# A change to a kernel

A Trainium2 kernel in raw Bass. Each change is traced through the code before it is run; then its result is given, and at the end why.

## The inputs

The reference program's inputs, by name, type and shape:

~~~text
L0_attn_x: float32 [2, 1024, 128]
L0_attn_Wq: float32 [128, 128]
L0_attn_Wk: float32 [128, 128]
L0_attn_Wv: float32 [128, 128]
L0_attn_Wo: float32 [128, 128]
L0_attn_Wd: float32 [1, 128]
L0_attn_bd: float32 [1]
L0_attn_out_scale: float32 [1]
L0_ffn_routers: float32 [4, 128, 16]
L0_ffn_W1: float32 [16, 128, 512]
L0_ffn_W2: float32 [16, 512, 128]
L1_attn_W_ctrl: float32 [128, 864]
L1_attn_b_ctrl: float32 [864]
L1_attn_W_block: float32 [64, 2, 2]
L1_attn_qconv_w: float32 [128, 4]
L1_attn_kconv_w: float32 [128, 4]
L1_attn_vconv_w: float32 [128, 4]
L1_attn_rms_m_w: float32 [8]
L1_attn_rms_v_w: float32 [128]
L1_attn_W_out: float32 [256, 128]
L1_attn_b_out: float32 [128]
L1_ffn_router_w: float32 [8, 128]
L1_ffn_router_b: float32 [8]
L1_ffn_expert_w: float32 [8, 128, 128]
L1_ffn_expert_b: float32 [8, 128]
~~~

## The kernel

This version passes the check below. Parts that the changes do not touch are left out, as marked.

~~~python
import math
import concourse.bass as bass
from concourse import mybir
from contextlib import ExitStack
F32 = mybir.dt.float32
BF16 = mybir.dt.bfloat16
I32 = mybir.dt.int32
ALU = mybir.AluOpType
ACT = mybir.ActivationFunctionType
AX_X = mybir.AxisListType.X
def build(nc, ins, out):
    x_in = ins["L0_attn_x"]
    B, S, D = x_in.shape
    P = 128
    N = B * S
    NT = N // P
    TB = S // P
# ... lines 18 to 23 left out
    G = 4
    NG = NT // G
# ... lines 26 to 28 left out
    E1 = ins["L1_ffn_expert_w"].shape[0]
    HD = ins["L1_attn_rms_m_w"].shape[0]
    H = D // HD
    K = ins["L1_attn_qconv_w"].shape[1]
    NCTRL = ins["L1_attn_W_ctrl"].shape[1]
    sizes = [D, D // 2, D, D, D, D, H, H, D]
    OFF = [sum(sizes[:n]) for n in range(len(sizes) + 1)]
    HS = 2
    HP = H // HS
    DP = D // HS
    CH = P // HS
    C = N // CH
    NC = S // C
    CB = 512 // C
    SB = 512 // DP
    XN = 2 * HD * HP * HD
    QR = 4
    JP = P // DP
    CG = 4
    NCG = NC // CG
    VL = 16
# ... lines 50 to 72 stand in the diff
    with ExitStack() as ctx:
        def sb(name, shape, dt=F32):
            return ctx.enter_context(nc.sbuf_tensor(name, shape, dt))
        def sem(name):
            return ctx.enter_context(nc.semaphore(name))
        PS = ctx.enter_context(nc.psum_tensor("PS", [P, 8, 512], F32))
        W1s = sb("W1s", [P, E * FF])
        W2s = sb("W2s", [P, E * FC * D])
        xres = sb("xres", [P, NT, D])
        xrow = sb("xrow", [P, NT, XW])
        xcur = xrow[:, :, 0:D]
# ... lines 84 to 92 left out
        ident = sb("ident", [P, P])
# ... lines 94 to 97 left out
        after = sb("after", [P, P])
# ... lines 99 to 117 left out
        mx = sb("mx", [P, NT])
# ... lines 119 to 143 left out
        ebias = ew_raw[:, 0:G, :]
# ... lines 145 to 153 left out
        obias = sb("obias", [P, D])
# ... lines 155 to 158 left out
        wmcol = sb("wmcol", [P, 1])
        wvcol = sb("wvcol", [P, 2])
        wo_m = sb("wo_m", [P, D])
        wo_v = sb("wo_v", [P, 2, D])
        headsel = sb("headsel", [P, H])
        headmean = sb("headmean", [P, H])
        headof = sb("headof", [P, H])
        headin = sb("headin", [P, HP])
        perm = sb("perm", [P, P])
        seqmean = sb("seqmean", [P, B])
        eps_col = sb("eps_col", [P, 1])
        eps_kq = sb("eps_kq", [P, 1])
        ones_row = sb("ones_row", [1, P])
        abraw = sb("abraw", [P, C, 2 * HP])
        ab = sb("ab", [P, C, 2 * HP])
        nstd = wraw[:, :, :].rearrange("p n d -> p (n d)").rearrange("p (n m) -> p n m", n=2)
        pred = ex[:, :, :].rearrange("p t e -> p (t e)")[:, 0:2 * HD * HP].rearrange("p (c h) -> p c h", h=HP)
        scratch = plane_tmp[:, :]
        vprod = wT[:, :, :].rearrange("p n d -> p (n d)")[:, 0:8 * VC].rearrange("p (r i q c) -> p r i q c", r=2, i=2, q=2)
        yprod = scratch[:, 0:4 * VC].rearrange("p (r i c) -> p r i c", r=2, i=2)
# ... lines 179 to 185 stand in the diff
        rev1 = rev[:, E - E1:E]
        U = 2 * S
        u = [W1s[:, n * U:(n + 1) * U] for n in range(4)] + [W2s[:, n * U:(n + 1) * U] for n in range(4)]
# ... lines 189 to 197 left out
        Mt = mpl.rearrange("p r i (t c) -> p r i t c", t=VL)
        Zt = zneg.rearrange("p r (t c) -> p r t c", t=VL)
        Kc = qT[:, :].rearrange("p (t h i) -> p t h i", t=C, h=HP)
        Qc = kT[:, :].rearrange("p (t h i) -> p t h i", t=C, h=HP)
        Vc = vtok[:, :, :].rearrange("p t d -> p (t d)").rearrange("p (t h i) -> p t h i", t=C, h=HP)
# ... lines 203 to 209 left out
        qeffT = u[4].rearrange("p (t c) -> p t c", t=C)
        olocT = swt[:, :, :].rearrange("p b (t c) -> p (b t) c", c=CH)
        PT = qT[:, 0:HD * CH].rearrange("p (i c) -> p i c", i=HD)
# ... lines 213 to 219 stand in the diff
        vT = u[7].rearrange("p (r t) -> p r t", r=2)
        vsq = slotbuf[:, 0:U].rearrange("p (r t) -> p r t", r=2)
        vstd, vinv = mx[:, :].rearrange("p (b t) -> p b t", b=B), first
        scaled = u[6].rearrange("p (n e o) -> p n e o", n=2, e=E1)
        oT = u[2]
        osq = wdec[:, :, :].rearrange("p b t -> p (b t)")
        ostd = ex[:, :, :].rearrange("p t e -> p (t e)")
        oinv = rt[:, :, :].rearrange("p t e -> p (t e)")
        oinvx = u[0]
        mT = u[1]
        selT = abraw[:, :, :].rearrange("p t h -> p (t h)")
# ... lines 231 to 285 left out
        ld_ebias = sem("ld_ebias")
# ... lines 287 to 293 left out
        pd_ev = sem("pd_ev")
# ... lines 295 to 309 left out
        sel_ready = sem("sel_ready")
        selT_mm = sem("selT_mm")
        selT_ev = sem("selT_ev")
# ... lines 313 to 316 left out
        rT_ev = sem("rT_ev")
        trans_mm = sem("trans_mm")
        trans_ev = sem("trans_ev")
        bd_ready = sem("bd_ready")
        s0_ready = sem("s0_ready")
        z_ready = sem("z_ready")
        scan_mm = [sem(f"scan_mm{b}") for b in range(B)]
        s_ready = [sem(f"s_ready{b}") for b in range(B)]
        bds_ready = sem("bds_ready")
        corr_mm = sem("corr_mm")
        y1_mm = sem("y1_mm")
        y1_ev = sem("y1_ev")
        ysum_mm = sem("ysum_mm")
        ysum_ev = sem("ysum_ev")
# ... lines 331 to 337 stand in the diff
        vstd_ready = sem("vstd_ready")
        vinv_ready = sem("vinv_ready")
        vp_mm = sem("vp_mm")
# ... lines 341 to 348 stand in the diff
        oms_mm = sem("oms_mm")
        ostd_ready = sem("ostd_ready")
        oinv_ready = sem("oinv_ready")
        oinvx_ready = sem("oinvx_ready")
        oinv_tr = sem("oinv_tr")
        m_ready = sem("m_ready")
        out_mm = sem("out_mm")
        x3_ready = sem("x3_ready")
        block = ctx.enter_context(nc.Block())
        LD_L1 = 16 * (4 + 2 * 3 + 6 * B + HS * HD + 2 * HS + 3)
# ... lines 359 to 370 left out
        def _(sp):
            for g in range(NG):
                sp.dma_start(xres[:, g * G:(g + 1) * G, :], x_tiles[:, g * G:(g + 1) * G, :]).then_inc(ld_x[g], 16)
# ... lines 374 to 446 left out
        def _(pool):
            seq = [0]
            def step(ins_):
                seq[0] += 1
                ins_.then_inc(pool_seq, 1)
                pool.wait_ge(pool_seq, seq[0])
# ... lines 453 to 532 left out
            def vec_join(m, z, m0, z0, m_out, z_out, n, op):
                for r in range(2):
                    seq[0] += 1
                    pool.tensor_tensor(vprod[:, r, :, :, 0:n], m[:, r, :, :].unsqueeze(2).to_broadcast([P, 2, 2, n]),
                                       m0, ALU.mult).then_inc(pool_seq, 1)
                step(pool.tensor_tensor(yprod[:, :, :, 0:n], m, z0.unsqueeze(1).to_broadcast([P, 2, 2, n]), ALU.mult))
                seq[0] += 1
                pool.tensor_tensor(m_out, vprod[:, :, 0, :, 0:n], vprod[:, :, 1, :, 0:n], ALU.add).then_inc(pool_seq, 1)
                step(pool.tensor_tensor(ysum[:, :, 0:n], yprod[:, :, 0, 0:n], yprod[:, :, 1, 0:n], ALU.add))
                return pool.tensor_tensor(z_out, ysum[:, :, 0:n], z, op)
# ... lines 543 to 545 left out
            def squared_lengths(n):
# ... lines 547 to 550 left out
                pool.tensor_tensor(nstd[:, n, :], sq[:, :, 0], sq[:, :, 1], ALU.add).then_inc(len2_ready, 1)
            pool.wait_ge(sincos, 2)
            step(pool.tensor_tensor(cosp, cosp, cosp, ALU.mult))
            pool.tensor_scalar(cosp, cosp, -2.0, 1.0, ALU.mult, ALU.add).then_inc(cos_ready, 1)
# ... lines 555 to 568 left out
            for t in range(C):
# ... lines 570 to 574 left out
                if t < 4:
# ... lines 576 to 581 left out
                    if t == 3:
                        step(pool.tensor_scalar(Zt[:, :, 0, :], Zt[:, :, 0, :], -1.0, None, ALU.mult))
                elif t < 4 + VSTEPS:
                    for v in range(1 + (t - 4) * (VL - 1) // VSTEPS, 1 + (t - 3) * (VL - 1) // VSTEPS):
# ... lines 586 to 596 stand in the diff
                for b in range(B):
                    pool.wait_ge(s_ready[b], CG * (g + 1) - 1)
                    c0 = b * NC + g * CG
                    pool.tensor_tensor(BDS[:, g % 2, b, :, :].rearrange("p c (j h) -> p (c j) h", h=HP),
# ... lines 601 to 606 stand in the diff
            def step(ins_):
                seq[0] += 1
                ins_.then_inc(dve_seq, 1)
                dve.wait_ge(dve_seq, seq[0])
            def norm_mean(n, g):
                tt = slice(g * G, (g + 1) * G)
                if n == 0:
                    dve.wait_ge(ld_x[g], 16)
                else:
                    dve.wait_ge(ld_tok[g], 16 * L)
                    dve.wait_ge(attn_added, B * (TB // G))
# ... lines 618 to 622 left out
            def norm_var(n, g):
                tt = slice(g * G, (g + 1) * G)
# ... lines 625 to 627 left out
                dve.tensor_scalar(stat[:, 1, tt], stat[:, 1, tt], 1.0 / D, 1e-5, ALU.mult, ALU.add).then_inc(ln_var, 1)
            def norm_scale(n, g):
                tt = slice(g * G, (g + 1) * G)
# ... lines 631 to 646 left out
            def route(l):
# ... lines 648 to 650 left out
                if l == 0:
                    dve.tensor_scalar(ldec[:, 0, :], lg[:, :, E], bd[:, 0:1], None, ALU.add).then_inc(dec_eps, 1)
# ... lines 653 to 817 left out
            def expert_sum(g):
                tt = slice(g * G, (g + 1) * G)
                dve.wait_ge(ysum_mm, (g + 1) * G)
                dve.tensor_tensor(xres[:, tt, :], xres[:, tt, :], PS[:, 6 + g % 2, :].rearrange("p (t d) -> p t d", t=G),
                                  ALU.add).then_inc(ysum_ev, 1)
            def route2():
                dve.tensor_tensor(lg1[:, 0, :, :], bank()[:, 0:NT * E1].rearrange("p (t e) -> p t e", t=NT),
                              rb1[:, :].unsqueeze(1).to_broadcast([P, NT, E1]), ALU.add).then_inc(pd_ev, 1)
                dve.wait_ge(pd_ev, job[0])
# ... lines 827 to 830 left out
            def choose2():
# ... lines 832 to 840 left out
                dve.tensor_tensor(sel[:, :, 0:E1], lg1[:, 0, :, :], wprob[:, :].unsqueeze(2).to_broadcast([P, NT, E1]),
                                  ALU.mult).then_inc(sel_ready, 1)
                dve.wait_ge(sel_ready, 1)
            for t in range(C):
# ... lines 845 to 857 left out
                elif t == ROUTE_AT + 2:
                    choose2()
                elif t in SUM_AT:
                    expert_sum(SUM_AT.index(t))
# ... lines 862 to 864 left out
                dve.tensor_tensor(xn, aX, tmp, ALU.subtract).then_inc(x_new, 1)
                dve.wait_ge(x_new, t + 1)
            def vec_start(k):
# ... lines 868 to 886 stand in the diff
                if n % 2 == 0:
                    step(dve.tensor_tensor(t4, Mt[:, r, i, :, :], y0[:, i, :].unsqueeze(1).to_broadcast([P, VL, VC]), ALU.mult))
                elif i == 0:
                    step(dve.tensor_tensor(Zt[:, r, :, :], Zt[:, r, :, :], t4, ALU.add))
                else:
                    dve.tensor_tensor(vT[:, r, :].rearrange("p (c t) -> p t c", t=VL), Zt[:, r, :, :], t4,
                                      ALU.add).then_inc(v_ready, 1)
                    dve.wait_ge(v_ready, r + 1)
            for k in range(VEARLY):
                vec_start(k)
            dve.wait_ge(trans_ev, 5)
            for b in range(B):
                dve.tensor_tensor(BD[:, 0, b, :, :].rearrange("p c (i h) -> p c i h", h=HP),
# ... lines 900 to 943 stand in the diff
                src = PS[:, half, :].rearrange("p (c t) -> p c t", t=C)
                cc = slice(half * (CH // NG), (half + 1) * (CH // NG))
                dve.tensor_tensor(oT[:, half * 512:(half + 1) * 512].rearrange("p (c t) -> p c t", t=C), src,
                                  olocT[:, :, cc].rearrange("p t c -> p c t"), ALU.add).then_inc(o_ready, 1)
            def lengths(n):
                half = ORDER[n]
                dve.wait_ge(ostd_ready, n + 1)
                dve.reciprocal(oinv[:, half * G * H:(half + 1) * G * H],
                               ostd[:, half * G * H:(half + 1) * G * H]).then_inc(oinv_ready, 1)
            def normed(n):
                half = ORDER[n]
# ... lines 955 to 985 stand in the diff
        @block.scalar
        def _(act):
            def norm_squares(n, g):
                act.wait_ge(centred, n * NG + g + 1)
                act.activation(xT[:, g * 512:(g + 1) * 512].rearrange("p (t d) -> p t d", t=G),
                               xcur[:, g * G:(g + 1) * G, :], ACT.Square).then_inc(squared, 1)
            def norm_roots(n, g):
                tt = slice(g * G, (g + 1) * G)
                act.wait_ge(ln_var, n * NG + g + 1)
                act.activation(stat[:, 2, tt], stat[:, 1, tt], ACT.Sqrt).then_inc(ln_std, 1)
            def tokens_T(l, g):
                act.wait_ge(xt_tr, l * NG + g + 1)
                act.activation(xT[:, g * 512:(g + 1) * 512], PS[:, g % 2, :], ACT.Copy).then_inc(xt_ready, 1)
# ... lines 999 to 1003 left out
            def qkv():
                for n in range(3 * NG):
# ... lines 1006 to 1012 left out
                    act.activation(dst, bank, ACT.Copy).then_inc(qkv_ready, 1)
            def attention(b):
                for j in reversed(range(TB)):
# ... lines 1016 to 1019 left out
                    act.activation(wdec[:, n % 2, 0:w], dist[:, S - w:S], ACT.Exp,
                                   scale=ldec[:, 2, b * TB + j:b * TB + j + 1]).then_inc(decay_w, 1)
                act.wait_ge(ret_mm, (b + 1) * TB)
                for h in range(S // 512):
                    if b:
                        act.wait_ge(proj_mm, b * (TB // G))
                    act.activation(retT[:, h * 512:(h + 1) * 512], PS[:, 4 + h, :], ACT.Copy).then_inc(ret_ev, 1)
            def tile_act(l, i, c):
# ... lines 1028 to 1034 left out
                if c >= 2:
# ... lines 1036 to 1040 left out
                    act.activation(yring[:, r, :], PS[:, 4 + c % 2, 0:D], ACT.Copy,
                                   scale=slot_w[:, r:r + 1]).then_inc(y_ev, 1)
# ... lines 1043 to 1088 left out
            def lengths(n):
                act.wait_ge(len2_ready, n + 1)
                act.activation(nstd[:, n, :], nstd[:, n, :], ACT.Sqrt, bias=eps_kq[:, 0:1]).then_inc(len_ready, 1)
# ... lines 1092 to 1123 left out
            for g in range(NG):
                act.activation(Vc[:, g * SB:(g + 1) * SB, :, :].rearrange("p t h i -> p (t h i)"), bank(), ACT.Copy).then_inc(pa_ev, 1)
            plane(2, zneg[:, 0, :], ACT.Silu)
            plane(3, zneg[:, 1, :], ACT.Silu)
            def reads_evac(g):
# ... lines 1129 to 1131 left out
                tt = slice(g * G, (g + 1) * G)
# ... lines 1133 to 1136 left out
                o.then_inc(rT_ev, 1)
            act.wait_ge(ab_ready, 1)
            act.wait_ge(xstate0, 1)
            def expert_scale(n):
                t = n // 2
                if t >= 2:
                    act.wait_ge(ysum_mm, t - 1)
                act.wait_ge(y1_mm, t + 1)
                act.wait_ge(sel_ready, 1)
                for e in range(n % 2 * (E1 // 2), (n % 2 + 1) * (E1 // 2)):
                    o = act.activation(scaled[:, t % 2, e, :], PS[:, 4 + e // 4, e % 4 * D:(e % 4 + 1) * D], ACT.Copy,
                                       scale=sel[:, t, e:e + 1])
                if n % 2:
                    o.then_inc(y1_ev, 1)
            for t in range(C):
# ... lines 1152 to 1159 left out
                if 2 <= t < 2 + NG:
                    g = t - 2
                    act.wait_ge(gate_mm, g + 1)
                    act.activation(gate[:, g * G:(g + 1) * G, :].rearrange("p t d -> p (t d)"), PS[:, 7, :],
                                   ACT.Sigmoid).then_inc(gate_ev, 1)
                if t == ROUTE_AT + 1:
                    act.wait_ge(sh1, 1)
                    act.activation(lg1[:, 2, :, :], lg1[:, 1, :, :], ACT.Exp).then_inc(ex1, 1)
                for n in HALVES_AT[t]:
# ... lines 1169 to 1175 stand in the diff
            for n in range(2):
                act.wait_ge(trans_mm, 2 + n)
                bank = PS[:, 1 + n, :].rearrange("p (i q c) -> p q i c", q=HS, c=CH)
                for q in range(HS):
                    act.activation(PT[part_rows(q), 4 * n:4 * n + 4, :], bank[part_rows(0), q, :, :], ACT.Copy).then_inc(trans_ev, 1)
            act.wait_ge(trans_mm, 4)
            act.activation(QT.rearrange("p (m j) c -> p j m c", j=JP), PS[:, 0, :].rearrange("p (j m c) -> p j m c", j=JP, c=CH),
# ... lines 1183 to 1189 stand in the diff
                act.wait_ge(vinv_ready, 1)
                g = ORDER[half]
                for t in range(g * G, (g + 1) * G):
# ... lines 1193 to 1217 stand in the diff
                act.activation(osq[:, half * 512:(half + 1) * 512], oT[:, half * 512:(half + 1) * 512],
                               ACT.Square).then_inc(osq_ready, 1)
# ... lines 1220 to 1226 stand in the diff
                act.wait_ge(oinv_ready, n + 1)
# ... lines 1228 to 1245 stand in the diff
                if l % L == 0:
                    pe.wait_ge(layer_x, l // L * NG + g + 1)
                else:
# ... lines 1249 to 1251 left out
                for t in range(G):
                    m = pe.transpose(PS[:, g % 2, t * P:(t + 1) * P], xcur[:, g * G + t, :], ident[:, :])
# ... lines 1254 to 1445 left out
            for t in range(NT):
                m = pe.matmul(o[:, t * E1:(t + 1) * E1], xT[:, t * P:(t + 1) * P], rw1[:, :], start=True, stop=True)
            m.then_inc(pd_mm, 1)
            pe.wait_ge(pa_ev, C_EV)
            def experts(t):
                if t:
                    pe.wait_ge(y1_ev, t)
                for n in range(E1 * D // 512):
                    m = pe.matmul(PS[:, 4 + n, :], xT[:, t * P:(t + 1) * P], ewT[:, n * 512:(n + 1) * 512],
                                  start=True, stop=True)
                m.then_inc(y1_mm, 1)
            def expert_sum(t):
# ... lines 1458 to 1471 stand in the diff
                pe.wait_ge(ysum_ev, NG - 1)
                for m in range(HD // JP):
                    o = pe.transpose(PS[:, 6, m * P:(m + 1) * P],
                                     x[:, HD + m * JP:HD + (m + 1) * JP, :, :].rearrange("p j h i -> p (j h i)"), ident[:, :])
                o.then_inc(trans_mm, 1)
                pe.wait_ge(rT_ev, C // G - 1)
                for n in range(2):
                    for i in range(4):
# ... lines 1480 to 1486 stand in the diff
                        cols = slice(j * 512 // JP, (j + 1) * 512 // JP)
                        o = pe.matmul(PS[part_rows(q), 0, cols], perm[:, j * DP:(j + 1) * DP],
                                      QT0[:, q, :, :].rearrange("p m c -> p (m c)"), start=True, stop=True)
                o.then_inc(trans_mm, 1)
            def reads(t):
                g = t // G
                if t % G == 0 and g >= 4:
                    pe.wait_ge(rT_ev, g - 3)
                pe.wait_ge(r_ready, t + 1)
                for i in range(HD):
                    m = pe.matmul(PS[:, g % 4, (t % G) * P:(t % G + 1) * P],
                                  qX[t % QR].rearrange("p c h i -> p (c h) i")[:, :, i], ident[:, :],
                                  start=(i == 0), stop=(i == HD - 1))
                m.then_inc(rT_mm, 1)
            experts(0)
            for t in range(C):
                if t < NG:
                    if t:
                        pe.wait_ge(gate_ev, t)
                    for n in range(G):
                        tt = t * G + n
                        pe.matmul(PS[:, 7, n * D:(n + 1) * D], xT[:, tt * P:(tt + 1) * P], wc[:, OFF[8]:OFF[9]],
                                  start=True, stop=False)
# ... lines 1510 to 1538 stand in the diff
                    else:
                        pe.wait_ge(bds_last, b + 1)
                ch = b * NC + c
                for q in range(HS):
# ... lines 1543 to 1568 stand in the diff
                    pe.wait_ge(bd_first, B)
                elif c % CG == 0:
                    pe.wait_ge(bd_ready, c // CG)
                for b in range(B):
                    pe.wait_ge(s_ready[b], c)
                    for q in range(HS):
# ... lines 1575 to 1632 stand in the diff
_INS = ["L0_attn_x", "L0_attn_Wq", "L0_attn_Wk", "L0_attn_Wv", "L0_attn_Wo", "L0_attn_Wd", "L0_attn_bd",
        "L0_attn_out_scale", "L0_ffn_routers", "L0_ffn_W1", "L0_ffn_W2", "L1_attn_W_ctrl", "L1_attn_b_ctrl",
        "L1_attn_W_block", "L1_attn_qconv_w", "L1_attn_kconv_w", "L1_attn_vconv_w", "L1_attn_rms_m_w",
# ... lines 1636 to 1657 left out
~~~

## The check

Each version is built for the chip and then run in the instruction-level simulator with its race detector on. The run must end, and the outputs must be finite and agree with the reference within bounds. A version can fail by a data race, a semaphore race, a deadlock, NaN or inf, wrong values, a read of memory that it has not written, or a refusal by the build. The simulator fills memory that was never written with NaN and refuses most reads of bytes that still belong to an earlier tile.

## Change 1, to the kernel above

~~~diff
--- before.py
+++ after.py
@@ -50,23 +50,28 @@
     VC = S // VL
     VP = VC // 2
     ORDER = (0, 2, 1, 3)
-    BIAS_AT = range(1, 1 + NG)
-    VEARLY, VSTART, VPER = 12, 1, 2
+    LAG = 5
+    VQ = VP // 2
+    VEARLY, VPER = 4, 3
+    VFILL = 1 + -(-(VQ - 1 - VEARLY) // VPER)
+    VFINAL = VFILL + 2
+    VADD = VFINAL + 9
+    VSUM, VINV = VADD + 1, VADD + 4
+    VPROJ = VINV + 1
+    READS_AT = NC // 2 + LAG + 1
+    LEN_AT, TURN_AT, PROJ_AT = READS_AT + 2, READS_AT + 5, READS_AT + 7
     ROUTE_AT = 1
     HALVES_AT = [(), (), (), ()] + [(2 * t - 8, 2 * t - 7) for t in range(4, 8)] + [(t,) for t in range(8, C)]
     EXPERTS_AT = {5: 1, 6: 2, 7: 3, 8: 4, **{2 * t - 1: t for t in range(5, NT)}}
     SUMS_AT = {5: 0, 6: 1, 7: 2, **{2 * t + 2: t for t in range(3, NT - 1)}}
-    SELT_AT = 9
+    SELT_AT = 4
     BK_AT = 3
     VSTEPS = C - 8
-    VODD = VSTART + -(-(VP - 1 - VEARLY) // VPER)
-    VFINAL = VODD + 1
-    VSUM, VINV = VFINAL + 10, VFINAL + 12
-    VPROJ = VINV + 1
     U_EV = 4 * NG + 3 * 2
     V_EV = U_EV + 2 * NG
     C_EV = V_EV + 2 * 2
-    assert B * NC * HS == P and B * (D // 2) == P and OFF[-1] == NCTRL and VPROJ + NG < NC
+    assert B * NC * HS == P and B * (D // 2) == P and OFF[-1] == NCTRL
+    assert VPROJ + 2 * NG < NC and PROJ_AT + 1 < NC
     assert D == P and (NS - PRE) % R == 0 and PRE > R
     xs_dram = [nc.dram_tensor(f"sorted_x{l}", [NS * P, XW], F32, kind="Internal") for l in range(L)]
     y_dram = nc.dram_tensor("results", [N + NS * P, D], F32, kind="Internal")
@@ -179,7 +184,9 @@
         ysum = scratch[:, 4 * VC:6 * VC].rearrange("p (r c) -> p r c", r=2)
         mpair = scratch[:, 6 * VC:6 * VC + 4 * VP].rearrange("p (r i c) -> p r i c", r=2, i=2)
         zpair = scratch[:, 8 * VC:8 * VC + 2 * VP].rearrange("p (r c) -> p r c", r=2)
-        yodd = scratch[:, 9 * VC:9 * VC + 2 * VP].rearrange("p (r c) -> p r c", r=2)
+        yfill = scratch[:, 9 * VC:9 * VC + 2 * VP].rearrange("p (r c) -> p r c", r=2)
+        mquad = scratch[:, 10 * VC:10 * VC + 4 * VQ].rearrange("p (r i c) -> p r i c", r=2, i=2)
+        zquad = scratch[:, 11 * VC:11 * VC + 2 * VQ].rearrange("p (r c) -> p r c", r=2)
         y0 = sb("y0", [P, 2, VC])
         lg1 = tcmpbuf[:, :].rearrange("p (n t e) -> p n t e", n=4, e=E1)
         sel = selbuf[:, :].rearrange("p (t e) -> p t e", t=NT)
@@ -213,7 +220,7 @@
         QT = qT[:, HD * CH:2 * HD * CH].rearrange("p (j c) -> p j c", j=HD)
         QT0 = u[2][:, 0:HD * CH].rearrange("p (q m c) -> p q m c", q=HS, c=CH)
         Sall = kT[:, 0:HD * CH].rearrange("p (c j) -> p c j", j=HD)
-        BD = u[0][:, 0:2 * B * CG * DP].rearrange("p (n b c m) -> p n b c m", n=2, b=B, c=CG)
+        BD = u[3][:, U // 2:U // 2 + 2 * B * CG * DP].rearrange("p (n b c m) -> p n b c m", n=2, b=B, c=CG)
         BDS = u[3][:, 0:2 * B * CG * DP].rearrange("p (n b c m) -> p n b c m", n=2, b=B, c=CG)
         gate = u[5].rearrange("p (t d) -> p t d", d=D)
         vproj = u[6].rearrange("p (t d) -> p t d", d=D)
@@ -331,7 +338,6 @@
         o_ready = sem("o_ready")
         planes_ready = sem("planes_ready")
         vec_done = sem("vec_done")
-        y0_ready = sem("y0_ready")
         v_ready = sem("v_ready")
         vsq_ready = sem("vsq_ready")
         vms_mm = sem("vms_mm")
@@ -341,8 +347,8 @@
         vp_ev = sem("vp_ev")
         gate_mm = sem("gate_mm")
         gate_ev = sem("gate_ev")
-        eb_mm = sem("eb_mm")
-        eb_ev = sem("eb_ev")
+        vadd_ready = sem("vadd_ready")
+        xg_ready = sem("xg_ready")
         bd_first = sem("bd_first")
         bds_last = sem("bds_last")
         osq_ready = sem("osq_ready")
@@ -586,11 +592,21 @@
                         vec_step(v)
                 elif t == 4 + VSTEPS:
                     m, z = Mt[:, :, :, VL - 1, :], Zt[:, :, VL - 1, :]
-                    vec_join(m[:, :, :, 1::2], z[:, :, 1::2], m[:, :, :, 0::2], z[:, :, 0::2], mpair, zpair, VP,
+                    step(vec_join(m[:, :, :, 1::2], z[:, :, 1::2], m[:, :, :, 0::2], z[:, :, 0::2], mpair, zpair, VP, ALU.add))
+                elif t == 5 + VSTEPS:
+                    vec_join(mpair[:, :, :, 1::2], zpair[:, :, 1::2], mpair[:, :, :, 0::2], zpair[:, :, 0::2], mquad, zquad, VQ,
                              ALU.add).then_inc(vec_done, 1)
             pool.wait_ge(r_ready, C)
             step(pool.memset(Sall[:, 0:1, :], 0.0))
             pool.memset(Sall[:, NC:NC + 1, :], 0.0).then_inc(s0_ready, 1)
+            def result_base(n):
+                tt = slice(ORDER[n] * G, (ORDER[n] + 1) * G)
+                pool.wait_ge(vp_ev, n + 1)
+                pool.wait_ge(ysum_ev, NG)
+                pool.wait_ge(gate_ev, NG)
+                step(pool.tensor_tensor(vproj[:, tt, :], vproj[:, tt, :], obias[:, :].unsqueeze(1).to_broadcast([P, G, D]), ALU.add))
+                step(pool.tensor_tensor(vproj[:, tt, :], vproj[:, tt, :], gate[:, tt, :], ALU.mult))
+                pool.tensor_tensor(xres[:, tt, :], xres[:, tt, :], vproj[:, tt, :], ALU.add).then_inc(xg_ready, 1)
             for g in range(NCG - 1):
                 if g >= 2:
                     pool.wait_ge(corr_mm, B * CG * (g - 1))
@@ -601,6 +617,8 @@
                                        Sall[:, c0:c0 + CG, :].rearrange("p c j -> p (c j)").unsqueeze(2).to_broadcast([P, CG * HD, HP]),
                                        headin[:, :].unsqueeze(1).to_broadcast([P, CG * HD, HP]),
                                        ALU.mult).then_inc(bds_ready, 1)
+            for n in range(NG):
+                result_base(n)
         @block.vector
         def _(dve):
             seq = [0]
@@ -868,19 +886,21 @@
                 if k == 0:
                     step(dve.memset(y0[:, :, 0], 0.0))
                     dve.wait_ge(vec_done, 1)
-                step(dve.scalar_tensor_tensor(out=y0[:, :, 2 * k + 2], in0=mpair[:, :, 0, k], scalar=y0[:, 0, 2 * k:2 * k + 1],
-                                              in1=zpair[:, :, k], op0=ALU.mult, op1=ALU.add))
-                step(dve.scalar_tensor_tensor(out=y0[:, :, 2 * k + 2], in0=mpair[:, :, 1, k], scalar=y0[:, 1, 2 * k:2 * k + 1],
-                                              in1=y0[:, :, 2 * k + 2], op0=ALU.mult, op1=ALU.add))
-            def vec_odd():
-                m, z = Mt[:, :, :, VL - 1, 0::2], Zt[:, :, VL - 1, 0::2]
+                a, c = 4 * k, 4 * k + 4
+                step(dve.scalar_tensor_tensor(out=y0[:, :, c], in0=mquad[:, :, 0, k], scalar=y0[:, 0, a:a + 1],
+                                              in1=zquad[:, :, k], op0=ALU.mult, op1=ALU.add))
+                step(dve.scalar_tensor_tensor(out=y0[:, :, c], in0=mquad[:, :, 1, k], scalar=y0[:, 1, a:a + 1],
+                                              in1=y0[:, :, c], op0=ALU.mult, op1=ALU.add))
+            def vec_fill(stride):
+                if stride == 4:
+                    n, m, z = VQ, mpair[:, :, :, 0::2], zpair[:, :, 0::2]
+                else:
+                    n, m, z = VP, Mt[:, :, :, VL - 1, 0::2], Zt[:, :, VL - 1, 0::2]
+                to = y0[:, :, stride // 2::stride]
                 for i in range(2):
-                    step(dve.tensor_tensor(yodd, m[:, :, i, :], y0[:, i, 0::2].unsqueeze(1).to_broadcast([P, 2, VP]), ALU.mult))
-                    o = dve.tensor_tensor(y0[:, :, 1::2], yodd, z if i == 0 else y0[:, :, 1::2], ALU.add)
-                    if i == 0:
-                        step(o)
-                o.then_inc(y0_ready, 1)
-                dve.wait_ge(y0_ready, 1)
+                    step(dve.tensor_tensor(yfill[:, :, 0:n], m[:, :, i, :],
+                                           y0[:, i, 0::stride].unsqueeze(1).to_broadcast([P, 2, n]), ALU.mult))
+                    step(dve.tensor_tensor(to, yfill[:, :, 0:n], z if i == 0 else to, ALU.add))
             def vec_final(n):
                 r, i = n // 4, n // 2 % 2
                 t4 = sinp.rearrange("p (t c) -> p t c", t=VL)
@@ -900,44 +920,10 @@
                                   PT[:, :, b * NC:b * NC + CG].rearrange("p i c -> p c i").unsqueeze(3).to_broadcast([P, CG, HD, HP]),
                                   headin[:, :].unsqueeze(1).unsqueeze(1).to_broadcast([P, CG, HD, HP]),
                                   ALU.mult).then_inc(bd_first, 1)
-            def expert_bias(g):
-                tt = slice(g * G, (g + 1) * G)
-                dve.wait_ge(eb_mm, g + 1)
-                dve.tensor_tensor(xres[:, tt, :], xres[:, tt, :], PS[:, g, :].rearrange("p (t d) -> p t d", t=G),
-                                  ALU.add).then_inc(eb_ev, 1)
-                dve.wait_ge(eb_ev, g + 1)
             dve.wait_ge(trans_ev, 6)
             dve.wait_ge(s0_ready, 1)
             for b in range(B):
                 dve.tensor_copy(Sall[:, b * NC + 1, :], QT[:, :, b * NC]).then_inc(s_ready[b], 1)
-            expert_sum(NG - 1)
-            dve.wait_ge(ysum_ev, NG)
-            for c in range(1, NC - 1):
-                for b in range(B):
-                    dve.wait_ge(scan_mm[b], c)
-                    dve.tensor_tensor(Sall[:, b * NC + c + 1, :], PS[:, 4 + b, 0:HD], QT[:, :, b * NC + c],
-                                      ALU.add).then_inc(s_ready[b], 1)
-                if c - 1 in BIAS_AT:
-                    expert_bias(BIAS_AT.index(c - 1))
-                for k in range(VEARLY + VPER * (c - VSTART), VEARLY + VPER * (c - VSTART + 1)):
-                    if VEARLY <= k < VP - 1:
-                        vec_start(k)
-                if c == VODD:
-                    vec_odd()
-                if VFINAL <= c < VFINAL + 8:
-                    vec_final(c - VFINAL)
-                if c == VINV:
-                    dve.wait_ge(vstd_ready, 1)
-                    dve.reciprocal(vinv[:, :], mx[:, :]).then_inc(vinv_ready, 1)
-            g = NCG - 1
-            dve.wait_ge(corr_mm, B * CG * (g - 1))
-            for b in range(B):
-                dve.wait_ge(s_ready[b], NC - 1)
-                c0 = b * NC + g * CG
-                dve.tensor_tensor(BDS[:, g % 2, b, :, :].rearrange("p c (j h) -> p (c j) h", h=HP),
-                                  Sall[:, c0:c0 + CG, :].rearrange("p c j -> p (c j)").unsqueeze(2).to_broadcast([P, CG * HD, HP]),
-                                  headin[:, :].unsqueeze(1).to_broadcast([P, CG * HD, HP]),
-                                  ALU.mult).then_inc(bds_last, 1)
             def reads(n):
                 half = ORDER[n]
                 dve.wait_ge(corr_mm, B * (NC // 2 if half % 2 == 0 else NC))
@@ -955,31 +941,59 @@
                 dve.wait_ge(o_ready, n + 1)
                 dve.wait_ge(oinv_tr, n + 1)
                 cols = slice(half * 512, (half + 1) * 512)
-                dve.scalar_tensor_tensor(out=mT[:, cols], in0=oT[:, cols], scalar=wmcol[:, 0:1], in1=PS[:, 6 + n % 2, :],
+                dve.scalar_tensor_tensor(out=mT[:, cols], in0=oT[:, cols], scalar=wmcol[:, 0:1], in1=PS[:, half, :],
                                          op0=ALU.mult, op1=ALU.mult).then_inc(m_ready, 1)
             def result(n):
                 half = ORDER[n]
                 tt = slice(half * G, (half + 1) * G)
                 dve.wait_ge(out_mm, n + 1)
-                dve.wait_ge(vp_ev, NG)
-                dve.wait_ge(gate_ev, NG)
-                step(dve.tensor_tensor(xcur[:, tt, :], PS[:, half, :].rearrange("p (t d) -> p t d", t=G),
-                                       vproj[:, tt, :], ALU.add))
-                step(dve.tensor_tensor(xcur[:, tt, :], xcur[:, tt, :], gate[:, tt, :], ALU.mult))
+                dve.wait_ge(xg_ready, n + 1)
+                step(dve.tensor_tensor(xcur[:, tt, :], PS[:, half, :].rearrange("p (t d) -> p t d", t=G), gate[:, tt, :], ALU.mult))
                 dve.tensor_tensor(xres[:, tt, :], xres[:, tt, :], xcur[:, tt, :], ALU.add).then_inc(x3_ready, 1)
-            reads(0)
-            reads(1)
-            lengths(0)
+            for c in range(1, NC - 1):
+                for b in range(B):
+                    dve.wait_ge(scan_mm[b], c)
+                    dve.tensor_tensor(Sall[:, b * NC + c + 1, :], PS[:, 4 + b, 0:HD], QT[:, :, b * NC + c],
+                                      ALU.add).then_inc(s_ready[b], 1)
+                for k in range(VEARLY + VPER * (c - 1), VEARLY + VPER * c):
+                    if k < VQ - 1:
+                        vec_start(k)
+                if c == VFILL:
+                    vec_fill(4)
+                    vec_fill(2)
+                elif c == VFILL + 1:
+                    expert_sum(NG - 1)
+                elif VFINAL <= c < VFINAL + 8:
+                    vec_final(c - VFINAL)
+                elif c == VADD:
+                    dve.wait_ge(vsq_ready, 2)
+                    dve.tensor_tensor(vsq[:, 0, :], vsq[:, 0, :], vsq[:, 1, :], ALU.add).then_inc(vadd_ready, 1)
+                elif c == VINV:
+                    dve.wait_ge(vstd_ready, 1)
+                    dve.reciprocal(vinv[:, :], mx[:, :]).then_inc(vinv_ready, 1)
+                for n in range(2):
+                    if c == READS_AT + n:
+                        reads(n)
+                    elif c == LEN_AT + n:
+                        lengths(n)
+                    elif c == TURN_AT + n:
+                        normed(n)
+            g = NCG - 1
+            dve.wait_ge(corr_mm, B * CG * (g - 1))
+            for b in range(B):
+                dve.wait_ge(s_ready[b], NC - 1)
+                c0 = b * NC + g * CG
+                dve.tensor_tensor(BDS[:, g % 2, b, :, :].rearrange("p c (j h) -> p (c j) h", h=HP),
+                                  Sall[:, c0:c0 + CG, :].rearrange("p c j -> p (c j)").unsqueeze(2).to_broadcast([P, CG * HD, HP]),
+                                  headin[:, :].unsqueeze(1).to_broadcast([P, CG * HD, HP]),
+                                  ALU.mult).then_inc(bds_last, 1)
             reads(2)
-            lengths(1)
             reads(3)
-            normed(0)
             lengths(2)
-            normed(1)
             lengths(3)
             result(0)
+            result(1)
             normed(2)
-            result(1)
             normed(3)
             result(2)
             result(3)
@@ -1169,7 +1183,7 @@
                     expert_scale(n)
                 if t == SELT_AT:
                     act.wait_ge(selT_mm, 1)
-                    act.activation(selT, PS[:, 7, :], ACT.Copy).then_inc(selT_ev, 1)
+                    act.activation(selT, PS[:, 6, :], ACT.Copy).then_inc(selT_ev, 1)
             act.wait_ge(trans_mm, 1)
             act.activation(QT0.rearrange("p q m c -> p m q c"), PS[:, 6, :].rearrange("p (m q c) -> p m q c", q=HS, c=CH),
                            ACT.Copy).then_inc(trans_ev, 1)
@@ -1183,7 +1197,6 @@
                            ACT.Copy).then_inc(trans_ev, 1)
             reads_evac(C // G - 1)
             act.wait_ge(trans_ev, 6)
-            VSQ_G = NCG - 1 - NG // 2
             PTb = PT.rearrange("p i (b c) -> p b c i", b=B)
             def vec_proj(half):
                 act.wait_ge(vp_mm, half + 1)
@@ -1193,25 +1206,6 @@
                     o = act.activation(vproj[:, t, :], PS[:, 6 + half % 2, t % G * D:(t % G + 1) * D],
                                        ACT.Copy, scale=vinv[:, t:t + 1])
                 o.then_inc(vp_ev, 1)
-            for g in range(1, NCG):
-                if g >= 2:
-                    for b in range(B):
-                        act.wait_ge(scan_mm[b], CG * (g - 1) - 1)
-                for h in range(HP):
-                    o = act.activation(BD[:, g % 2, :, :, h::HP], PTb[:, :, g * CG:(g + 1) * CG, :],
-                                       ACT.Copy, scale=headin[:, h:h + 1])
-                o.then_inc(bd_ready, 1)
-                if g == VSQ_G:
-                    for r in range(2):
-                        act.wait_ge(v_ready, r + 1)
-                        act.activation(vsq[:, r, :], vT[:, r, :], ACT.Square).then_inc(vsq_ready, 1)
-                    act.wait_ge(vms_mm, 1)
-                    act.activation(vstd[:, :], PS[:, 6, 0:NT].rearrange("p (t b) -> p b t", b=B), ACT.Sqrt,
-                                   bias=eps_col[:, 0:1]).then_inc(vstd_ready, 1)
-                elif g > VSQ_G:
-                    half = 2 * (g - VSQ_G - 1)
-                    vec_proj(half)
-                    vec_proj(half + 1)
             def squares(n):
                 half = ORDER[n]
                 act.wait_ge(o_ready, n + 1)
@@ -1220,7 +1214,7 @@
             def roots(n):
                 half = ORDER[n]
                 act.wait_ge(oms_mm, n + 1)
-                act.activation(ostd[:, half * G * H:(half + 1) * G * H], PS[:, 4 + n % 2, 0:G * H], ACT.Sqrt,
+                act.activation(ostd[:, half * G * H:(half + 1) * G * H], PS[:, half, 0:G * H], ACT.Sqrt,
                                bias=eps_col[:, 0:1]).then_inc(ostd_ready, 1)
             def spread(n):
                 half = ORDER[n]
@@ -1228,18 +1222,45 @@
                 act.activation(oinvx[:, half * 512:(half + 1) * 512].rearrange("p (n j h) -> p n j h", j=HD, h=HP),
                                oinv[:, half * G * H:(half + 1) * G * H].rearrange("p (n h) -> p n h", h=HP)
                                .unsqueeze(2).to_broadcast([P, G * HS, HD, HP]), ACT.Copy).then_inc(oinvx_ready, 1)
+            def blocks(g):
+                if g >= 2:
+                    for b in range(B):
+                        act.wait_ge(scan_mm[b], CG * (g - 1) - 1)
+                for h in range(HP):
+                    o = act.activation(BD[:, g % 2, :, :, h::HP], PTb[:, :, g * CG:(g + 1) * CG, :],
+                                       ACT.Copy, scale=headin[:, h:h + 1])
+                o.then_inc(bd_ready, 1)
+            def vec_square(r):
+                act.wait_ge(v_ready, r + 1)
+                act.activation(vsq[:, r, :], vT[:, r, :], ACT.Square).then_inc(vsq_ready, 1)
+            blocks(1)
+            blocks(2)
+            blocks(3)
+            vec_square(0)
+            blocks(4)
+            vec_square(1)
+            blocks(5)
+            act.wait_ge(vms_mm, 1)
+            act.activation(vstd[:, :], PS[:, 6, 0:NT].rearrange("p (t b) -> p b t", b=B), ACT.Sqrt,
+                           bias=eps_col[:, 0:1]).then_inc(vstd_ready, 1)
+            blocks(6)
+            vec_proj(0)
             squares(0)
+            blocks(7)
+            squares(1)
+            vec_proj(1)
             roots(0)
-            squares(1)
             spread(0)
             roots(1)
-            squares(2)
+            vec_proj(2)
             spread(1)
-            roots(2)
-            squares(3)
-            spread(2)
-            roots(3)
-            spread(3)
+            vec_proj(3)
+            for n in range(2, NG):
+                squares(n)
+            for n in range(2, NG):
+                roots(n)
+            for n in range(2, NG):
+                spread(n)
         @block.tensor
         def _(pe):
             def tokens_T(l, g):
@@ -1458,14 +1479,16 @@
                 pe.wait_ge(y1_ev, t + 1)
                 g, n = t // G, t % G
                 if t == 0:
-                    pe.wait_ge(pd_ev, dj[0])
+                    pe.wait_ge(selT_ev, 1)
+                    pe.wait_ge(ld_ebias, 16 * G)
                 if n == 0 and g >= 2:
                     pe.wait_ge(ysum_ev, g - 1)
                 if n == 0 and g == 1:
-                    pe.wait_ge(selT_ev, 1)
+                    pe.wait_ge(gate_ev, NG)
+                o = PS[:, 6 + g % 2, n * D:(n + 1) * D]
                 for e in range(E1):
-                    m = pe.matmul(PS[:, 6 + g % 2, n * D:(n + 1) * D], ident[:, :], scaled[:, t % 2, e, :], start=(e == 0), stop=(e == E1 - 1))
-                m.then_inc(ysum_mm, 1)
+                    pe.matmul(o, ident[:, :], scaled[:, t % 2, e, :], start=(e == 0), stop=False)
+                pe.matmul(o, selT[:, g * P:(g + 1) * P], ebias[:, n, :], start=False, stop=True).then_inc(ysum_mm, 1)
             def transitions():
                 pe.wait_ge(x_new, C)
                 x = X[C % 2]
@@ -1480,7 +1503,6 @@
                         o = pe.transpose(PS[part_rows(0), 1 + n, i * P:(i + 1) * P],
                                          x.rearrange("p c h i -> p (c h) i")[:, 0:DP, n * 4 + i], ident[:, :])
                     o.then_inc(trans_mm, 1)
-                expert_sum(NT - 1)
                 pe.wait_ge(trans_ev, 1)
                 for q in range(HS):
                     for j in range(JP):
@@ -1510,29 +1532,25 @@
                         m = pe.matmul(PS[:, 7, n * D:(n + 1) * D], ones_row[0:1, :], ogbias[0:1, :],
                                       start=False, stop=True)
                     m.then_inc(gate_mm, 1)
+                if t == SELT_AT:
+                    pe.wait_ge(sel_ready, 1)
+                    pe.wait_ge(pd_ev, dj[0])
+                    for g in range(NG):
+                        m = pe.transpose(PS[:, 6, g * P:(g + 1) * P], sel[:, g * G:(g + 1) * G, :].rearrange("p t e -> p (t e)"),
+                                         ident[:, :])
+                    m.then_inc(selT_mm, 1)
                 if t in EXPERTS_AT:
                     experts(EXPERTS_AT[t])
                 if t in SUMS_AT:
                     expert_sum(SUMS_AT[t])
-                if t == SELT_AT:
-                    pe.wait_ge(gate_ev, NG)
-                    for g in range(NG):
-                        m = pe.transpose(PS[:, 7, g * P:(g + 1) * P], sel[:, g * G:(g + 1) * G, :].rearrange("p t e -> p (t e)"),
-                                         ident[:, :])
-                    m.then_inc(selT_mm, 1)
-                if t == C - 1:
-                    transitions()
-                reads(t)
-            def expert_bias(g):
-                if g == 0:
-                    pe.wait_ge(ld_ebias, 16 * G)
-                    pe.wait_ge(rT_ev, C // G)
-                pe.matmul(PS[:, g, :], selT[:, g * P:(g + 1) * P], ebias.rearrange("p t o -> p (t o)"),
-                          start=True, stop=True).then_inc(eb_mm, 1)
+                if t < C - 1:
+                    reads(t)
+            transitions()
+            expert_sum(NT - 1)
             def correct(b, c):
                 g = c // CG
                 if c == 0 and b == 0:
-                    pe.wait_ge(eb_ev, NG)
+                    pe.wait_ge(rT_ev, C // G)
                 if c % CG == 0:
                     if g < NCG - 1:
                         pe.wait_ge(bds_ready, B * g + b + 1)
@@ -1543,26 +1561,49 @@
                     m = pe.matmul(PS[part_rows(q), ch // CB, (ch % CB) * C:(ch % CB + 1) * C], BDS[part_rows(q), g % 2, b, c % CG, :],
                                   qeffT[part_rows(q), :, ch], start=True, stop=True)
                 m.then_inc(corr_mm, 1)
-            def vec_squares():
-                pe.wait_ge(vsq_ready, 2)
-                for t in range(TB):
-                    for r in range(2):
-                        m = pe.matmul(PS[:, 6, t * B:(t + 1) * B], vsq[:, r, t * P:(t + 1) * P], seqmean[:, :],
-                                      start=(r == 0), stop=(r == 1))
-                m.then_inc(vms_mm, 1)
-            def vec_proj(n):
+            def vec_squares(tiles):
+                pe.wait_ge(vadd_ready, 1)
+                pe.wait_ge(ysum_ev, NG)
+                for t in tiles:
+                    m = pe.matmul(PS[:, 6, t * B:(t + 1) * B], vsq[:, 0, t * P:(t + 1) * P], seqmean[:, :], start=True, stop=True)
+                if t == TB - 1:
+                    m.then_inc(vms_mm, 1)
+            def vec_proj(n, tiles):
                 if n == 0:
                     pe.wait_ge(vstd_ready, 1)
                 if n >= 2:
                     pe.wait_ge(vp_ev, n - 1)
                 b = n % 2
                 half = slice(b * 64, (b + 1) * 64)
-                for t in range(G):
+                for t in tiles:
                     tb = ORDER[n] % 2 * G + t
                     for r in range(2):
                         m = pe.matmul(PS[:, 6 + b, t * D:(t + 1) * D], vT[half, r, tb * P:(tb + 1) * P], wo_v[half, r, :],
                                       start=(r == 0), stop=(r == 1))
-                m.then_inc(vp_mm, 1)
+                if t == G - 1:
+                    m.then_inc(vp_mm, 1)
+            def mean_squares(n):
+                half = ORDER[n]
+                pe.wait_ge(osq_ready, n + 1)
+                for t in range(G):
+                    tt = half * G + t
+                    m = pe.matmul(PS[:, half, t * H:(t + 1) * H], osq[:, tt * P:(tt + 1) * P], headmean[:, :],
+                                  start=True, stop=True)
+                m.then_inc(oms_mm, 1)
+            def turn(n):
+                half = ORDER[n]
+                pe.wait_ge(oinvx_ready, n + 1)
+                for t in range(G):
+                    tt = half * G + t
+                    m = pe.transpose(PS[:, half, t * P:(t + 1) * P], oinvx[:, tt * P:(tt + 1) * P], ident[:, :])
+                m.then_inc(oinv_tr, 1)
+            def project(n):
+                half = ORDER[n]
+                pe.wait_ge(m_ready, n + 1)
+                for t in range(G):
+                    tt = half * G + t
+                    m = pe.matmul(PS[:, half, t * D:(t + 1) * D], mT[:, tt * P:(tt + 1) * P], wo_m[:, :], start=True, stop=True)
+                m.then_inc(out_mm, 1)
             pe.wait_ge(trans_ev, 6)
             for c in range(1, NC - 1):
                 if c == 1:
@@ -1575,58 +1616,28 @@
                         m = pe.matmul(PS[part_rows(q), 4 + b, 0:HD], BD[part_rows(q), (c // CG) % 2, b, c % CG, :],
                                       Sall[part_rows(q), b * NC + c, :], start=True, stop=True)
                     m.then_inc(scan_mm[b], 1)
-                    if c >= 2 * CG:
-                        correct(b, c - 2 * CG)
-                if c in BIAS_AT:
-                    expert_bias(BIAS_AT.index(c))
-                if c == VSUM:
-                    vec_squares()
-                if VPROJ <= c < VPROJ + NG:
-                    vec_proj(c - VPROJ)
-            for c in range(NC - 1 - 2 * CG, NC):
+                    if c >= LAG:
+                        correct(b, c - LAG)
+                if c == 1:
+                    reads(C - 1)
+                if VSUM <= c < VSUM + 2:
+                    vec_squares(range((c - VSUM) * TB // 2, (c - VSUM + 1) * TB // 2))
+                if VPROJ <= c < VPROJ + 2 * NG:
+                    n, k = (c - VPROJ) // 2, (c - VPROJ) % 2
+                    vec_proj(n, range(k * G // 2, (k + 1) * G // 2))
+                for n in range(2):
+                    if c == READS_AT + 1 + n:
+                        mean_squares(n)
+                    elif c == TURN_AT - 1 + n:
+                        turn(n)
+                    elif c == PROJ_AT + n - 1:
+                        project(n)
+            for c in range(NC - 1 - LAG, NC):
                 for b in range(B):
                     correct(b, c)
-            for b in range(B):
-                pe.wait_ge(s_ready[b], NC - 1)
-            def mean_squares(n):
-                half = ORDER[n]
-                pe.wait_ge(osq_ready, n + 1)
-                if n >= 2:
-                    pe.wait_ge(ostd_ready, n - 1)
-                for t in range(G):
-                    tt = half * G + t
-                    m = pe.matmul(PS[:, 4 + n % 2, t * H:(t + 1) * H], osq[:, tt * P:(tt + 1) * P], headmean[:, :],
-                                  start=True, stop=True)
-                m.then_inc(oms_mm, 1)
-            def turn(n):
-                half = ORDER[n]
-                if n == 0:
-                    pe.wait_ge(vp_ev, NG)
-                pe.wait_ge(oinvx_ready, n + 1)
-                if n >= 2:
-                    pe.wait_ge(m_ready, n - 1)
-                for t in range(G):
-                    tt = half * G + t
-                    m = pe.transpose(PS[:, 6 + n % 2, t * P:(t + 1) * P], oinvx[:, tt * P:(tt + 1) * P], ident[:, :])
-                m.then_inc(oinv_tr, 1)
-            def project(n):
-                half = ORDER[n]
-                pe.wait_ge(m_ready, n + 1)
-                for t in range(G):
-                    tt = half * G + t
-                    o = PS[:, half, t * D:(t + 1) * D]
-                    pe.matmul(o, mT[:, tt * P:(tt + 1) * P], wo_m[:, :], start=True, stop=False)
-                    m = pe.matmul(o, ones_row[0:1, :], obias[0:1, :], start=False, stop=True)
-                m.then_inc(out_mm, 1)
-            mean_squares(0)
-            mean_squares(1)
-            turn(0)
             mean_squares(2)
-            turn(1)
-            project(0)
             mean_squares(3)
             turn(2)
-            project(1)
             turn(3)
             project(2)
             project(3)
~~~

### Trace

1. Hunks in order.
- Constants: schedule numbers, SELT_AT 9 to 4, BIAS_AT gone.
- `yfill`, `mquad`, `zquad` in `scratch`.
- `BD` from `u[0]` to the upper half of `u[3]`.
- Semaphores: `y0_ready`, `eb_mm`, `eb_ev` out; `vadd_ready`, `xg_ready` in.
- Pool: second `vec_join`, `result_base`.
- DVE: `vec_start` by fours, `vec_fill`, expert bias removed, reads, lengths and turns inside the scan loop; banks by `half`.
- ACT: `selT` from bank 6, new order of blocks, squares, projections.
- PE: bias matmul in `expert_sum`, `selT` transposes at t=4, `reads(C - 1)` in the scan, correction lag 5, split projections, output stages in banks 0 to 3.

2. Numbers. The input shape [2, 1024, 128] and G=4 give B=2, NT=16, N=2048, S=1024, C=NC=32, TB=8, U=2048, VC=64, VP=32, VQ=16, NCG=8. HD=8 follows from the two groups of four PT rows. Then VFILL=5, VFINAL=7, VADD=16, VSUM=17, VINV=20, VPROJ=21, READS_AT=22, LEN_AT=24, TURN_AT=27, PROJ_AT=29. The asserts read 29 < 32 and 30 < 32.

3. Is every `y0` element written? Early k is 0..3; c=1 gives 4..6, c=2 7..9, c=3 10..12, c=4 13 and 14. Indices 4..60 exist, with 0 from the memset. `vec_fill(4)` makes 2,6..62 from `mpair` evens, `vec_fill(2)` the odd ones from `Mt` evens. Each operation is a `step`, so same-engine reads wait. `vec_final` starts at c=7.

4. Pool joins at t=28 and t=29, both below 32. The first ends in `step(...)`; the second's `m_out` is counted in `seq` and waited on before the last add, whose `vec_done` the DVE waits for. `mquad` fills 640..703, `zquad` 704..735, `yfill` 576..639: disjoint. The size of `plane_tmp` is left out.

5. Can `selT` at t=4 deadlock? DVE raises `sel_ready` at t=3. PE t=3 waits `gate_ev` 3, which ACT raises early in t=4, before its `selT_mm` wait. PE t=4 transposes into bank 6, ACT copies, PE t=5 waits `selT_ev` before writing bank 6. Bank 7's first sum waits `gate_ev` NG. The DMA behind `ld_ebias` is left out, so its gate cannot be checked against the earlier t=5 wait.

6. Is the folded bias equal to the old one? The old matmul used all `ebias` blocks for each token group; the new one uses `ebias[:, n, :]` for columns n*D, the same product by columns. The first expert matmul starts the group, the bias has start=False, and groups in the bank are sequential. Under the Trainium skill's PSUM page, a later start clears bits, not data, so completed columns survive. The `ysum_mm` increment sits on the last matmul.

7. Transitions now precede `expert_sum(15)`. Bank 6 waits for `ysum_ev` 3, and sum 15 uses bank 7. ACT raises `y1_ev` 16 within its t=31 iteration, before its `trans_mm` wait. DVE consumes sum 3 at c=6, and PE waits `ysum_ev` NG before bank 6 at c=17.

8. `reads(31)` follows scan c=1. It needs `r_ready` 32 and writes bank 3, which transitions (6, 1, 2, 0) leave alone. ACT raises `trans_ev` 6 before `reads_evac(7)`, so PE reaches it. `correct(0,0)` at c=5 waits `rT_ev` 8 before using banks 0 to 3.

9. Does the new `BD` meet a live reader? It holds 2*2*4*64=1024 elements at u[3][1024:2048]; `BDS` holds 0..1023. DVE writes `BD[:, 0]` after `trans_ev` 5, when X has been transposed. However, `reads(31)` still has `qX[3]` to read, and the placement of `qX` is on left-out lines. Were it in that upper half, `reads(31)` could read overwritten data. The printed lines neither show nor exclude that. ACT's `BD[:, 1]` comes after `reads_evac(7)`.

10. Scan middle. ACT order: `vec_square(0)` needs c=10; `blocks(4)` needs scan 11, and PE needs it at 16. `vec_square(1)` needs c=14, before DVE's wait at c=16. PE c=17 and 18 produce `vms_mm`; ACT raises `vstd_ready`; DVE inverts at c=20; PE projects at c=21. `blocks(5)` needs scan 15 and is used at 20.

11. Scan late. DVE c=22 `reads(0)` waits `corr_mm` 32, reached at PE c=20. ACT reaches `squares(0)` after `vec_proj(0)`, whose matmuls end at c=22; PE c=23 waits `osq_ready` 1. `blocks(7)` needs scan 23, so `squares(1)` serves PE c=24. DVE c=24 writes Sall first, then waits for `roots(0)`, behind `vec_proj(1)`; PE finishes that at c=24 from `s_ready` 24. `spread(0)` serves `turn(0)` at c=26. `vec_proj(2)` needs PE c=26, then `spread(1)` serves c=27. `normed` at 27 and 28 precedes project at 28 and 29. No cycle.

12. Banks: half 0 and 2 are finished while corrections 16..31 write banks 1 and 3. Each reuse of bank `half` follows its reader: `osq_ready` after `reads`, `oinvx_ready` after `roots`, `m_ready` after `normed`. Banks 6 and 7 are guarded by `vstd_ready`, `ysum_ev` and `vp_ev`. `oinvx` in u[0] no longer meets `BD`.

13. `result_base`: operands are all in SBUF, legal on Pool. (vproj+obias)*gate plus projection*gate equals the old expression. `xres` is ordered by `ysum_ev` before and `xg_ready` after. One question stays: the old code read only `obias[0:1, :]`, the new one reads every partition. The tile is `[P, D]`, whereas `ones_row` is `[1, P]`, which suggests a broadcast load; the load line is left out.

14. Tail. Corrections 26..31 follow c=30's 25; `bds_last` comes from DVE after `corr_mm` 48, reached at c=28. DVE then reads halves 1 and 3 after 64 corrections; ACT and PE follow in matching order. The removed `s_ready` wait guarded banks 4 and 5, no longer reused.

15. No printed line closes into a fault. The riskiest access is `BD` in u[3] beside the late `reads(31)`, unresolved because the `qX` line is hidden; next is `obias` on all partitions, supported only by its shape. For the visible traffic, the riskiest access is bank `half` reuse during the scan, closed by `pe.wait_ge(osq_ready, n + 1)`. The forecast is a pass; a race through `BD` would be the likeliest failure.

Verdict before the run: it passes the check (chance of passing: 66 in 100).

### Result

The version passed the check.

## Why change 1 passed

A near version failed with a data race:

~~~text
PsumBankConflict: PSUM bank conflict (core 0): PE WRITE(PS) and the earlier PE WRITE(PS) both use PSUM bank 6, partitions 0-31, and nothing orders them: the earlier instruction is PE instruction #1882 and engine PE is only synchronized with PE instructions through #1873. PSUM collision: two Tensor Engine matmuls from different row tiles (stationary operands at SBUF partitions 0 and 32, tiling mode 32x128) write the same PSUM bank quadrant (partitions 0-127 and 0-127) without ordering. The PE array runs different row tiles of one tiling mode concurrently; on trn2 this is NRT error 1004 (PSUM_COLLISION) at 4 or more fp32 columns per matmul and silently wrong sums at 1-2 columns.
[cut]
~~~

From that version to this one:

~~~diff
--- before.py
+++ after.py
@@ -53,5 +53,5 @@
     LAG = 5
     VQ = VP // 2
-    VEARLY, VPER = 4, 2
+    VEARLY, VPER = 4, 3
     VFILL = 1 + -(-(VQ - 1 - VEARLY) // VPER)
     VFINAL = VFILL + 2
@@ -1489,6 +1489,5 @@
                 for e in range(E1):
                     pe.matmul(o, ident[:, :], scaled[:, t % 2, e, :], start=(e == 0), stop=False)
-                rows = slice(n * 32, n * 32 + 32)
-                pe.matmul(o, selT[rows, g * P:(g + 1) * P], ebias[rows, n, :], start=False, stop=True).then_inc(ysum_mm, 1)
+                pe.matmul(o, selT[:, g * P:(g + 1) * P], ebias[:, n, :], start=False, stop=True).then_inc(ysum_mm, 1)
             def transitions():
                 pe.wait_ge(x_new, C)
~~~

The place that could most easily have broken is the bias product folded into the PE's `expert_sum`. `pe.matmul(o, selT[:, g * P:(g + 1) * P], ebias[:, n, :], start=False, stop=True)` reads all 128 partitions, as the `ident[:, :]` matmuls do. Every write of a sum into bank 6 or 7 therefore uses the full row span, and PE order is enough for the accumulation.

The near version took `rows = slice(n * 32, n * 32 + 32)`. Its message names stationary operands at partitions 0 and 32 in tiling mode 32x128, both writing bank 6. That fits the bias matmuls for `n` = 0 and `n` = 1, likely the pair, since the message quotes no line. #1873 and #1882 are nine apart, the length of one token's sum (eight expert matmuls and one bias).

The deciding rule stands in the message, and the Trainium skill's PSUM page agrees: different row tiles of one tiling mode may not write one bank quadrant at the same time.

The full-row form gives the same bias because the removed `expert_bias` also multiplied all rows of `selT` by all of `ebias`, here split by columns. The `VPER` change does not touch this conflict.

On a chip. No chip run of this version is shown, and a pass in the simulator leaves that open.

The trace in hindsight. The forecast was right. Step 6 decided the values: the column split equals the old product. It never asked which PE row tiles write bank 6, the fault of the near version; the bank checks in steps 7 and 12 treat only reuse after readers. The recounted schedule holds: VFILL 5, VADD 16, VINV 20, VPROJ 21, `corr_mm` 32 at c=20 and 48 at c=28. Steps 4, 5, 9 and 13 rested on left-out lines: the size of `plane_tmp`, the DMA behind `ld_ebias`, the place of `qX`, the load of `obias`. The pass settles these doubts for the simulator: no race through `BD`, no hang on `ld_ebias`, no unwritten `obias` partition.

To carry over. When a small matmul is folded into a PSUM accumulation, check the start partition and row count of its stationary operand against every other matmul writing that bank: in one tiling mode, slices at partitions 0 and 32 are different row tiles, and PE queue order does not keep their writes to one bank quadrant apart.
